# A change to a kernel

A Trainium2 kernel in Tile for eight cores. Each change is traced through the code before it is run; then its result is given, and at the end why.

## The inputs

From the reference program:

~~~python
kernel_name = 'mk_xattn_seq_d1_seqx_r4_c0a098'
~~~

The reference program's inputs, by name, type and shape, before any split over the cores:

~~~text
x: bfloat16 [2, 1024, 256]
ctx_768: bfloat16 [2, 154, 192]
L0_xattn_ln1_g: bfloat16 [256]
L0_xattn_ln1_b: bfloat16 [256]
L0_xattn_ln2_g: bfloat16 [256]
L0_xattn_ln2_b: bfloat16 [256]
L0_xattn_ln3_g: bfloat16 [256]
L0_xattn_ln3_b: bfloat16 [256]
L0_xattn_sa_wq: bfloat16 [256, 1024]
L0_xattn_sa_wk: bfloat16 [256, 1024]
L0_xattn_sa_wv: bfloat16 [256, 1024]
L0_xattn_sa_wo: bfloat16 [1024, 256]
L0_xattn_sa_bo: bfloat16 [256]
L0_xattn_ca_wq: bfloat16 [256, 1024]
L0_xattn_ca_wk: bfloat16 [192, 1024]
L0_xattn_ca_wv: bfloat16 [192, 1024]
L0_xattn_ca_wo: bfloat16 [1024, 256]
L0_xattn_ca_bo: bfloat16 [256]
L0_xattn_ff_w1: bfloat16 [256, 2048]
L0_xattn_ff_b1: bfloat16 [2048]
L0_xattn_ff_w2: bfloat16 [1024, 256]
L0_xattn_ff_b2: bfloat16 [256]
~~~

## The kernel

This version passes the check below. Lines that stand in the diff are not repeated here, as marked.

~~~python
import contextlib
import functools
import concourse.bass as bass
from concourse import masks, mybir
from concourse.kernels.custom_comms.operand import DstId, remote_transfer
from concourse.libnrt import (
    TRN2_NUM_CORES_PER_NODE,
    PhysicalAddress,
    get_dma_mask_from_physical,
    logical_to_physical_core_id,
)
BF = mybir.dt.bfloat16
F32 = mybir.dt.float32
ACT = mybir.ActivationFunctionType
ALU = mybir.AluOpType
NODE = TRN2_NUM_CORES_PER_NODE
CHIP = [list(range(8))]
EPS = 1e-5
NH = 16
VW = 65
KW = 512
CW = KW + 2 * 4 * VW
def input_shard_spec():
    return {
        "x": ("core_a", ("core_b", "hbm"), None),
        "ctx_768": ("core_a", None, None),
    }
@functools.cache
def phys_table(node):
    return tuple(logical_to_physical_core_id(lg, node, trn_type="TRN2") for lg in range(NODE))
@functools.cache
def routes(node, lg, targets):
    ps = phys_table(node)
    per = min(16, min(bin(get_dma_mask_from_physical(ps[lg], ps[t])).count("1") for t in targets)) // len(targets)
    taken, out = 0, []
    for t in targets:
        free = get_dma_mask_from_physical(ps[lg], ps[t]) & ~taken
        mine = [e for e in range(16) if free >> e & 1][:per]
        assert len(mine) == per
        m = sum(1 << e for e in mine)
        taken |= m
        out.append((t, m))
    return tuple(out)
def arms_n():
    return NODE if phys_table(0) == phys_table(1) else 4 * NODE
def send_to(node, lg, targets, sem, src, dst_of):
    ps = phys_table(node)
    res = []
    for t, m in routes(node, lg, targets):
        pa = PhysicalAddress.from_phys(ps[t])
        res.append(
            remote_transfer(
                dst_ids=[DstId(rid=pa.rid, pnc=pa.pnc)],
                dma_engine_mask=m,
                remote_sem=sem,
                src=src,
                dst=dst_of(t),
            )
        )
    return res
def kernel(tc, ins, outs):
# ... lines 62 to 106 stand in the diff
        nc.gpsimd.memset(neghalf[:], -0.5)
# ... lines 108 to 118 stand in the diff
            nc.vector.bn_aggr(out=mv[:], in_=st[:])
            ve = wp.tile([128, 1], F32, tag="ve", name="ve")
            nc.vector.tensor_scalar(out=ve[:], in0=mv[:, 1:2], scalar1=EPS, scalar2=None, op0=ALU.add)
            rs = wp.tile([128, 1], F32, tag="rs", name="rs")
            nc.gpsimd.tensor_tensor(out=rs[:], in0=ve[:], in1=neghalf[:], op=ALU.pow)
            xh = wp.tile([128, 256], BF, tag="xh", name="xh")
# ... lines 125 to 357 stand in the diff
~~~

## The check

Each version is built for the chip and then run in the instruction-level simulator with its race detector on. The run must end, and the outputs must be finite and agree with the reference within bounds. A version can fail by a data race, a semaphore race, a deadlock, NaN or inf, wrong values, a read of memory that it has not written, or a refusal by the build. The simulator fills memory that was never written with NaN and refuses most reads of bytes that still belong to an earlier tile. Tile gives a tile its slot at its first write; tiles of one tag take their slots in the order in which the code first writes them, while other ready work may be reordered; a deadlock over slots is found when the kernel is built. The race detector takes semaphore waits and drains, with what follows from them, as order. Queue order serves between TensorE's matmuls and transposes, except in the row-tile case below; on another engine it does not order a compute instruction's write after an earlier compute instruction's read, whatever the distance. It also counts as data races, when nothing orders them, two engines on one PSUM bank and 32-partition quadrant, reads included; two matmuls from different row tiles of one tiling mode into one bank and quadrant; and two Pool instructions in which different Q7 cores both read or both write the same 16 partitions, the cores being counted from each operand's start partition. A wait on an engine's compute instruction covers its earlier compute instructions. Most reads of SBUF or PSUM bytes last written under another tensor's name are refused, padding included.

## Change 1, to the kernel above

~~~diff
--- before.py
+++ after.py
@@ -62,45 +62,59 @@
     nc = tc.nc
     I = {k.replace("L0_xattn_", ""): v for k, v in ins.items()}
     out = outs[0]
+    SYNC = mybir.DependencyInfo(mybir.DependencyClass.Sync, mybir.DependencyReason.DATA)
+    ENG = mybir.EngineType
     with (
         tc.sbuf_pool(name="const", bufs=1) as cp,
         tc.sbuf_pool(name="work", bufs=3) as wp,
         tc.psum_pool(name="psc", bufs=2) as pss,
-        tc.psum_pool(name="psm", bufs=4) as psm,
+        tc.psum_pool(name="psa", bufs=2) as psa,
+        tc.psum_pool(name="psm", bufs=2) as psm,
         contextlib.ExitStack() as stack,
     ):
         x_sb = cp.tile([128, 2, 256], BF, name="x_sb")
         nc.sync.dma_start(out=x_sb[:], in_=I["x"].rearrange("o (t p) d -> p (o t) d", p=128))
-        vec = cp.tile([28, 128], BF, name="vec")
-        for i, n in enumerate(("ln1_g", "ln1_b", "ln2_g", "ln2_b", "ln3_g", "ln3_b")):
-            nc.scalar.dma_start(out=vec[2 * i : 2 * i + 2, :], in_=I[n].rearrange("(a b) -> a b", b=128))
-        nc.scalar.dma_start(out=vec[12:28, :], in_=I["ff_b1"].rearrange("(a b) -> a b", b=128))
-        wqkv = cp.tile([128, 4, 3, 2, 256], BF, name="wqkv")
-        for c in range(4):
-            for j, n in enumerate(("sa_wq", "sa_wk", "sa_wv")):
-                nc.sync.dma_start(
-                    out=wqkv[:, c, j],
-                    in_=I[n].rearrange("(k p) n -> p k n", p=128)[:, :, c * 256 : c * 256 + 256],
-                )
+        vec1 = cp.tile([4, 128], BF, name="vec1")
+        for i, n in enumerate(("ln1_g", "ln1_b")):
+            nc.scalar.dma_start(out=vec1[2 * i : 2 * i + 2, :], in_=I[n].rearrange("(a b) -> a b", b=128))
+        wqkv = cp.tile([128, 3, 2, 1024], BF, name="wqkv")
+        WQ = ("sa_wk", "sa_wq", "sa_wv")
+        for lo, hi in ((0, 256), (256, 1024)):
+            for j, n in enumerate(WQ):
+                nc.sync.dma_start(out=wqkv[:, j, :, lo:hi], in_=I[n].rearrange("(k p) n -> p k n", p=128)[:, :, lo:hi])
         ctx_sb = cp.tile([77, 2, 192], BF, name="ctx_sb")
-        nc.sync.dma_start(out=ctx_sb[:], in_=I["ctx_768"].rearrange("o (t p) d -> p (o t) d", p=77))
         cwk = cp.tile([96, 2, 1024], BF, name="cwk")
-        nc.sync.dma_start(out=cwk[:], in_=I["ca_wk"].rearrange("(k p) n -> p k n", p=96))
         cwv = cp.tile([96, 2, 1024], BF, name="cwv")
-        nc.sync.dma_start(out=cwv[:], in_=I["ca_wv"].rearrange("(k p) n -> p k n", p=96))
+        vec2 = cp.tile([24, 128], BF, name="vec2")
         bo = cp.tile([128, 3, 256], BF, name="bo")
-        for j, n in enumerate(("sa_bo", "ca_bo", "ff_b2")):
-            nc.sync.dma_start(out=bo[:, j], in_=I[n][:].unsqueeze(0).to_broadcast([128, 256]))
         wo = cp.tile([128, 8, 256], BF, name="wo")
-        nc.sync.dma_start(out=wo[:], in_=I["sa_wo"].rearrange("(k p) n -> p k n", p=128))
         cwq = cp.tile([128, 2, 1024], BF, name="cwq")
-        nc.sync.dma_start(out=cwq[:], in_=I["ca_wq"].rearrange("(k p) n -> p k n", p=128))
         cwo = cp.tile([128, 8, 256], BF, name="cwo")
-        nc.sync.dma_start(out=cwo[:], in_=I["ca_wo"].rearrange("(k p) n -> p k n", p=128))
         w1 = cp.tile([128, 2, 2048], BF, name="w1")
-        nc.sync.dma_start(out=w1[:], in_=I["ff_w1"].rearrange("(k p) n -> p k n", p=128))
         w2 = cp.tile([128, 8, 256], BF, name="w2")
-        nc.sync.dma_start(out=w2[:], in_=I["ff_w2"].rearrange("(k p) n -> p k n", p=128))
+        def late_loads(after):
+            dmas = [
+                (ctx_sb[:], I["ctx_768"].rearrange("o (t p) d -> p (o t) d", p=77)),
+                (cwk[:], I["ca_wk"].rearrange("(k p) n -> p k n", p=96)),
+                (cwv[:], I["ca_wv"].rearrange("(k p) n -> p k n", p=96)),
+            ]
+            for i, n in enumerate(("ln2_g", "ln2_b", "ln3_g", "ln3_b")):
+                dmas.append((vec2[2 * i : 2 * i + 2, :], I[n].rearrange("(a b) -> a b", b=128)))
+            dmas.append((vec2[8:24, :], I["ff_b1"].rearrange("(a b) -> a b", b=128)))
+            for j, n in enumerate(("sa_bo", "ca_bo", "ff_b2")):
+                dmas.append((bo[:, j], I[n][:].unsqueeze(0).to_broadcast([128, 256])))
+            dmas += [
+                (wo[:], I["sa_wo"].rearrange("(k p) n -> p k n", p=128)),
+                (cwq[:], I["ca_wq"].rearrange("(k p) n -> p k n", p=128)),
+                (cwo[:], I["ca_wo"].rearrange("(k p) n -> p k n", p=128)),
+                (w1[:], I["ff_w1"].rearrange("(k p) n -> p k n", p=128)),
+                (w2[:], I["ff_w2"].rearrange("(k p) n -> p k n", p=128)),
+            ]
+            for o, i in dmas:
+                d = nc.sync.dma_start(out=o, in_=i)
+                tc.add_manual_dep(d.ins, after.ins.name, SYNC, reason="after the exchange starts")
+        warm = cp.tile([128, 512], BF, name="warm")
+        nc.vector.memset(warm[:], 0.0)
         ident = cp.tile([128, 128], BF, name="ident")
         masks.make_identity(nc, ident[:])
         neghalf = cp.tile([128, 1], F32, name="neghalf")
@@ -108,11 +122,13 @@
         nc.scalar.preload_act_table(ACT.Exp)
         def ps1(shape, dt=F32):
             return psm.tile(shape, dt, tag="m", name="m")
-        vps = ps1([128, 28], BF)
-        nc.tensor.transpose(vps[:], vec[:], ident[0:28, 0:28])
-        vecT = cp.tile([128, 28], F32, name="vecT")
-        nc.vector.tensor_copy(out=vecT[:], in_=vps[:])
-        def layernorm_T(src, gi, hT, col):
+        def pacc():
+            return psa.tile([128, 512], F32, tag="acc", name="acc")
+        def psc():
+            return pss.tile([128, 2, 512], F32, tag="sc", name="sc")
+        vec1T = cp.tile([128, 4], F32, name="vec1T")
+        vec2T = cp.tile([128, 24], F32, name="vec2T")
+        def ln_stats(src, name):
             st = wp.tile([128, 6], F32, tag="st", name="st")
             nc.vector.bn_stats(out=st[:], in_=src)
             mv = wp.tile([128, 2], F32, tag="mv", name="mv")
@@ -125,233 +141,349 @@
             nc.vector.tensor_scalar(
                 out=xh[:], in0=src, scalar1=mv[:, 0:1], scalar2=rs[:], op0=ALU.subtract, op1=ALU.mult
             )
+            return xh
+        def ln_T(xh, g, b, hT, col, act=False):
             tp = ps1([128, 2, 128], BF)
             for k in range(2):
                 nc.tensor.transpose(tp[:, k], xh[:, k * 128 : k * 128 + 128], ident[:])
             for k in range(2):
-                nc.vector.tensor_scalar(
-                    out=hT[:, k, col : col + 128], in0=tp[:, k],
-                    scalar1=vecT[:, gi + k : gi + k + 1], scalar2=vecT[:, gi + 2 + k : gi + 3 + k],
-                    op0=ALU.mult, op1=ALU.add,
-                )
-        hT = cp.tile([128, 2, 256], BF, name="hT")
-        for t in range(2):
-            layernorm_T(x_sb[:, t], 0, hT, t * 128)
-        xb = cp.tile([128, 2, 256], F32, name="xb")
-        for t in range(2):
-            nc.gpsimd.tensor_tensor(out=xb[:, t], in0=x_sb[:, t], in1=bo[:, 0], op=ALU.add)
+                o = hT[:, k, col : col + 128]
+                if act:
+                    nc.scalar.activation(out=o, in_=tp[:, k], func=ACT.Identity, scale=g[:, k : k + 1], bias=b[:, k : k + 1])
+                else:
+                    nc.vector.tensor_scalar(out=o, in0=tp[:, k], scalar1=g[:, k : k + 1], scalar2=b[:, k : k + 1],
+                                            op0=ALU.mult, op1=ALU.add)
         qT = [cp.tile([128, 2, 256], BF, name=f"qT{c}") for c in range(4)]
         kv = [cp.tile([128, CW], BF, name=f"kv{c}") for c in range(4)]
         kvr = [cp.tile([128, 3, CW], BF, name=f"kvr{c}") for c in range(4)]
         gath = [cp.tile([128, 7, 256], BF, name=f"gath{t}") for t in range(2)]
+        hT = cp.tile([128, 2, 256], BF, name="hT")
         def kv_views(ap):
             kt = ap[:, 0:KW].rearrange("p (r n) -> p r n", r=2)
             va = ap[:, KW:CW].rearrange("p (t h e) -> p t h e", t=2, h=4)
             return kt, va
         for c in range(4):
-            kt, va = kv_views(kv[c])
-            nc.gpsimd.memset(va[:, :, :, 64:65], 1.0)
-        for t in range(2):
-            nc.gpsimd.memset(gath[t][:], 0.0)
-        def project(c):
-            kt, va = kv_views(kv[c])
-            kp = ps1([128, 2, 256])
+            nc.gpsimd.memset(kv_views(kv[c])[1][:, :, :, 64:65], 1.0)
+        v2 = cp.tile([77, 2, NH, VW], BF, name="v2")
+        nc.gpsimd.memset(v2[:, :, :, 64:65], 1.0)
+        def proj_k(c, j=0, dst=None, eng=None):
+            kp = ps1([128, 2, 256]) if j == 0 else pacc()[:].rearrange("p (r n) -> p r n", r=2)
             for r in range(2):
                 for k in range(2):
-                    nc.tensor.matmul(kp[:, r], lhsT=wqkv[:, c, 1, k, r * 128 : r * 128 + 128], rhs=hT[:, k],
+                    lo = c * 256 + r * 128
+                    nc.tensor.matmul(kp[:, r], lhsT=wqkv[:, j, k, lo : lo + 128], rhs=hT[:, k],
                                      start=(k == 0), stop=(k == 1))
-            nc.vector.tensor_copy(out=kt, in_=kp[:])
+            if j == 0:
+                nc.vector.tensor_copy(out=kv_views(kv[c])[0], in_=kp[:])
+            elif c == 0:
+                nc.scalar.copy(out=qT[c][:], in_=kp[:])
+            else:
+                nc.vector.tensor_copy(out=qT[c][:], in_=kp[:])
+        def proj_v(c):
+            va = kv_views(kv[c])[1]
             vp = ps1([128, 2, 256])
             for t in range(2):
                 for k in range(2):
-                    nc.tensor.matmul(vp[:, t], lhsT=hT[:, k, t * 128 : t * 128 + 128], rhs=wqkv[:, c, 2, k],
-                                     start=(k == 0), stop=(k == 1))
-            nc.scalar.copy(out=va[:, :, :, 0:64], in_=vp[:].rearrange("p t (h e) -> p t h e", h=4))
-            qp = ps1([128, 2, 256])
-            for r in range(2):
-                for k in range(2):
-                    nc.tensor.matmul(qp[:, r], lhsT=wqkv[:, c, 0, k, r * 128 : r * 128 + 128], rhs=hT[:, k],
-                                     start=(k == 0), stop=(k == 1))
-            nc.vector.tensor_copy(out=qT[c][:], in_=qp[:])
-        for c in range(4):
-            project(c)
-        cc = stack.enter_context(
-            tc.collective(replica_groups=CHIP, shared_outs=[k[:] for k in kvr + gath], sems=6)
-        )
-        if True:
-            for c in range(4):
-                for arm in tc.SwitchCoreId([mybir.EngineType.Pool], n=arms_n()):
-                    lg, node = arm.logical, arm.node_id_4 & 1
-                    base = lg - lg % 4
-                    targets = tuple(base + (lg + d) % 4 for d in (1, 2, 3))
-                    cc.remote_dma_fused(
-                        send_to(node, lg, targets, cc.sems[c].sem, kv[c][:],
-                                lambda t: kvr[c][:, (lg - t - 1) % 4])
-                    )
-                cc.wait_inc(cc.sems[c], 15, acquire=[kvr[c][:]])
+                    nc.tensor.matmul(vp[:, t], lhsT=hT[:, k, t * 128 : t * 128 + 128],
+                                     rhs=wqkv[:, 2, k, c * 256 : c * 256 + 256], start=(k == 0), stop=(k == 1))
+            src = vp[:].rearrange("p t (h e) -> p t h e", h=4)
+            if c == 0:
+                return nc.vector.tensor_copy(out=va[:, :, :, 0:64], in_=src)
+            return nc.scalar.copy(out=va[:, :, :, 0:64], in_=src)
         ctxT = cp.tile([96, 2, 154], BF, name="ctxT")
-        cps = ps1([96, 2, 2, 78], BF)
-        for k in range(2):
-            for t in range(2):
-                nc.tensor.transpose(cps[:, k, t, 0:77], ctx_sb[:, t, k * 96 : k * 96 + 96], ident[0:77, 0:77])
-        nc.vector.tensor_copy(out=ctxT[:].rearrange("p k (t n) -> p k t n", t=2), in_=cps[:, :, :, 0:77])
         k2T = cp.tile([128, 8, 154], BF, name="k2T")
-        for j0, n in ((0, 3), (3, 3), (6, 2)):
+        def f_vec2():
+            vps = ps1([128, 24], BF)
+            nc.tensor.transpose(vps[:], vec2[:], ident[0:24, 0:24])
+            nc.vector.tensor_copy(out=vec2T[:], in_=vps[:])
+        def f_ctxT():
+            cps = ps1([96, 2, 2, 78], BF)
+            for k in range(2):
+                for t in range(2):
+                    nc.tensor.transpose(cps[:, k, t, 0:77], ctx_sb[:, t, k * 96 : k * 96 + 96], ident[0:77, 0:77])
+            nc.vector.tensor_copy(out=ctxT[:].rearrange("p k (t n) -> p k t n", t=2), in_=cps[:, :, :, 0:77])
+        def f_k2(j0, n):
             kp = ps1([128, 3, 154])
             for j in range(n):
                 for k in range(2):
                     nc.tensor.matmul(kp[:, j], lhsT=cwk[:, k, (j0 + j) * 128 : (j0 + j) * 128 + 128],
                                      rhs=ctxT[:, k], start=(k == 0), stop=(k == 1))
             nc.vector.tensor_copy(out=k2T[:, j0 : j0 + n], in_=kp[:, 0:n])
-        v2 = cp.tile([77, 2, NH, VW], BF, name="v2")
-        nc.gpsimd.memset(v2[:, :, :, 64:65], 1.0)
-        for t in range(2):
-            for h in range(2):
-                vp = ps1([77, 512])
-                for k in range(2):
-                    nc.tensor.matmul(vp[:], lhsT=ctxT[:, k, t * 77 : t * 77 + 77], rhs=cwv[:, k, h * 512 : h * 512 + 512],
-                                     start=(k == 0), stop=(k == 1))
-                nc.vector.tensor_copy(out=v2[:, t, h * 8 : h * 8 + 8, 0:64],
-                                      in_=vp[:].rearrange("p (h e) -> p h e", e=64))
-        def finish_heads(acc, nheads, o_bf, oT, head0):
-            a = acc[:, 0 : nheads * VW].rearrange("p (h e) -> p h e", e=VW)
-            r = wp.tile([128, 4], F32, tag="r", name="r")
-            nc.vector.reciprocal(out=r[:, 0:nheads], in_=a[:, :, 64])
-            nc.vector.tensor_tensor(
-                out=o_bf[:, 0 : nheads * 64].rearrange("p (h e) -> p h e", e=64),
-                in0=a[:, :, 0:64],
-                in1=r[:, 0:nheads].unsqueeze(2).to_broadcast([128, nheads, 64]),
-                op=ALU.mult,
+        def f_v2(t, h):
+            vp = ps1([77, 512])
+            for k in range(2):
+                nc.tensor.matmul(vp[:], lhsT=ctxT[:, k, t * 77 : t * 77 + 77], rhs=cwv[:, k, h * 512 : h * 512 + 512],
+                                 start=(k == 0), stop=(k == 1))
+            nc.vector.tensor_copy(out=v2[:, t, h * 8 : h * 8 + 8, 0:64],
+                                  in_=vp[:].rearrange("p (h e) -> p h e", e=64))
+        class Chunk:
+            def __init__(self, qsel, ksel, vsel, part, oT, c):
+                self.q, self.k, self.v, self.part, self.oT, self.c = qsel, ksel, vsel, part, oT, c
+                self.acc = None
+                self.pts = {}
+            def qk(self, u, items):
+                n = len(items)
+                part = self.part
+                sc = psc()
+                for s, (r, kt) in enumerate(items):
+                    for hh in range(2):
+                        lo = hh * 64
+                        nc.tensor.matmul(sc[0:part, hh, s * 128 : s * 128 + 128],
+                                         lhsT=self.k(r, kt)[lo : lo + 64], rhs=self.q(r)[lo : lo + 64],
+                                         start=True, stop=True)
+                pt = wp.tile([128, 2, 512], BF, tag="pt", name="pt", bufs=12)
+                nc.scalar.activation(out=pt[0:part], in_=sc[0:part], func=ACT.Exp, scale=0.125)
+                self.pts[u] = (pt, items)
+            def pv(self, u, last=False):
+                first = self.acc is None
+                if first:
+                    self.acc = pacc()
+                pt, items = self.pts.pop(u)
+                for s, (r, kt) in enumerate(items):
+                    for hh in range(2):
+                        idx = r * 2 + hh
+                        nc.tensor.matmul(self.acc[:, idx * VW : idx * VW + VW],
+                                         lhsT=pt[0 : self.part, hh, s * 128 : s * 128 + 128], rhs=self.v(r, kt, hh),
+                                         start=first, stop=last and s >= len(items) - 2, skip_group_check=True)
+                        first = False
+            def norm(self):
+                a = self.acc[:, 0 : 4 * VW].rearrange("p (h e) -> p h e", e=VW)
+                rr = wp.tile([128, 4], F32, tag="r", name="r")
+                nc.vector.reciprocal(out=rr[:], in_=a[:, :, 64])
+                self.o = wp.tile([128, 256], BF, tag="o", name="o")
+                nc.vector.tensor_tensor(
+                    out=self.o[:].rearrange("p (h e) -> p h e", e=64), in0=a[:, :, 0:64],
+                    in1=rr[:].unsqueeze(2).to_broadcast([128, 4, 64]), op=ALU.mult,
+                )
+            def trans(self):
+                tp = ps1([128, 2, 128], BF)
+                for j in range(2):
+                    nc.tensor.transpose(tp[:, j], self.o[:, j * 128 : j * 128 + 128], ident[:])
+                nc.vector.tensor_copy(out=self.oT[:, 2 * self.c : 2 * self.c + 2], in_=tp[:])
+        def self_chunk(t, c, oT):
+            def src(kt):
+                return kv_views(kv[c][:] if kt < 2 else kvr[c][:, kt // 2 - 1])
+            return Chunk(
+                lambda r: qT[c][:, r, t * 128 : t * 128 + 128],
+                lambda r, kt: src(kt)[0][:, r, (kt % 2) * 128 : (kt % 2) * 128 + 128],
+                lambda r, kt, hh: src(kt)[1][:, kt % 2, r * 2 + hh],
+                128, oT, c,
             )
-            tp = ps1([128, 2, 128], BF)
-            for j in range(2):
-                nc.tensor.transpose(tp[:, j], o_bf[:, j * 128 : j * 128 + 128], ident[:])
-            nc.vector.tensor_copy(out=oT[:, head0 // 2 : head0 // 2 + 2], in_=tp[:])
-        def attend(items, part, accs, started, qsel, ksel, vsel):
-            n = len(items)
-            sc = pss.tile([128, 2, 512], F32, tag="sc", name="sc")
-            for s, (p, kt) in enumerate(items):
-                for hh in range(2):
-                    lo = hh * 64
-                    nc.tensor.matmul(sc[0:part, hh, s * 128 : s * 128 + 128],
-                                     lhsT=ksel(p, kt)[lo : lo + 64], rhs=qsel(p)[lo : lo + 64],
-                                     start=True, stop=True)
-            pt = wp.tile([128, 2, 512], BF, tag="pt", name="pt", bufs=4)
-            if n == 4:
-                nc.scalar.activation(out=pt[0:part], in_=sc[0:part], func=ACT.Exp, scale=0.125)
-            else:
-                nc.scalar.activation(out=pt[0:part, :, 0 : n * 128], in_=sc[0:part, :, 0 : n * 128], func=ACT.Exp, scale=0.125)
-            for s, (p, kt) in enumerate(items):
-                for hh in range(2):
-                    key, idx, last = accs[p][0], (p % 2) * 2 + hh, kt == accs[p][1]
-                    nc.tensor.matmul(key[:, idx * VW : idx * VW + VW],
-                                     lhsT=pt[0:part, hh, s * 128 : s * 128 + 128], rhs=vsel(p, kt, hh),
-                                     start=(id(key) not in started), stop=last, skip_group_check=True)
-                    started.add(id(key))
-        def self_attention(t, oT):
-            def qsel(p):
-                return qT[p // 2][:, p % 2, t * 128 : t * 128 + 128]
-            def src(p, kt):
-                c = p // 2
-                if kt < 2:
-                    return kv_views(kv[c])
-                return kv_views(kvr[c][:, kt // 2 - 1])
-            def ksel(p, kt):
-                return src(p, kt)[0][:, p % 2, (kt % 2) * 128 : (kt % 2) * 128 + 128]
-            def vsel(p, kt, hh):
-                return src(p, kt)[1][:, kt % 2, (p % 2) * 2 + hh]
-            for c in range(4):
-                acc = ps1([128, 512])
-                accs = {p: (acc, 7) for p in (2 * c, 2 * c + 1)}
-                started = set()
-                items = [(2 * c + r, kt) for kt in range(8) for r in range(2)]
-                for u in range(4):
-                    attend(items[4 * u : 4 * u + 4], 128, accs, started, qsel, ksel, vsel)
-                o_bf = wp.tile([128, 256], BF, tag="o", name="o")
-                finish_heads(acc, 4, o_bf, oT, 4 * c)
-        def cross_attention(t, q2T, oT):
-            def qsel(p):
-                return q2T[:, p]
-            def ksel(p, kt):
-                return k2T[:, p, kt * 77 : kt * 77 + 77]
-            def vsel(p, kt, hh):
-                return v2[:, kt, 2 * p + hh]
-            for c in range(4):
-                acc = ps1([128, 512])
-                accs = {p: (acc, 1) for p in (2 * c, 2 * c + 1)}
-                attend([(2 * c + r, kt) for kt in range(2) for r in range(2)], 77, accs, set(), qsel, ksel, vsel)
-                o_bf = wp.tile([128, 256], BF, tag="o", name="o")
-                finish_heads(acc, 4, o_bf, oT, 4 * c)
+        def cross_chunk(c, q2T, oT):
+            return Chunk(
+                lambda r: q2T[:, 2 * c + r],
+                lambda r, kt: k2T[:, 2 * c + r, kt * 77 : kt * 77 + 77],
+                lambda r, kt, hh: v2[:, kt, 4 * c + 2 * r + hh],
+                77, oT, c,
+            )
         def out_proj(oT, w, res, dst):
             ps = ps1([128, 256])
             for j in range(8):
                 nc.tensor.matmul(ps[:], lhsT=oT[:, j], rhs=w[:, j], start=(j == 0), stop=(j == 7))
             nc.vector.tensor_tensor(out=dst, in0=ps[:], in1=res, op=ALU.add)
-        def middle(t):
-            oT = wp.tile([128, 8, 128], BF, tag="oT", name="oT", bufs=2)
-            self_attention(t, oT)
-            x1 = wp.tile([128, 256], F32, tag="x1", name="x1", bufs=2)
-            out_proj(oT, wo, xb[:, t], x1[:])
-            x1b = wp.tile([128, 256], F32, tag="x1b", name="x1b", bufs=2)
-            nc.gpsimd.tensor_tensor(out=x1b[:], in0=x1[:], in1=bo[:, 1], op=ALU.add)
-            h2T = wp.tile([128, 2, 128], BF, tag="h2T", name="h2T", bufs=2)
-            layernorm_T(x1[:], 4, h2T, 0)
-            q2T = wp.tile([128, 8, 128], BF, tag="q2T", name="q2T", bufs=2)
-            for g in range(2):
-                qp = ps1([128, 4, 128])
+        def T(shape, dt, name):
+            return [cp.tile(shape, dt, name=f"{name}{t}") for t in range(2)]
+        xb, x1, x1b, x2, x2b = (T([128, 256], F32, n) for n in ("xb", "x1", "x1b", "x2", "x2b"))
+        oT, oT2, q2T, fT = (T([128, 8, 128], BF, n) for n in ("oT", "oT2", "q2T", "fT"))
+        h2T, h3T = (T([128, 2, 128], BF, n) for n in ("h2T", "h3T"))
+        y = T([128, 256], BF, "y")
+        ge = [cp.tile([128, 8, 128], F32, name=f"ge{t}") for t in range(2)]
+        def p_out1(t):
+            nc.gpsimd.tensor_tensor(out=xb[t][:], in0=x_sb[:, t], in1=bo[:, 0], op=ALU.add)
+            out_proj(oT[t], wo, xb[t][:], x1[t][:])
+        xh2, xh3 = {}, {}
+        def p_ln2a(t):
+            xh2[t] = ln_stats(x1[t][:], "2")
+            nc.gpsimd.tensor_tensor(out=x1b[t][:], in0=x1[t][:], in1=bo[:, 1], op=ALU.add)
+        def p_ln2b(t):
+            ln_T(xh2[t], vec2T[:, 0:2], vec2T[:, 2:4], h2T[t], 0)
+        def p_q2(t, g):
+            qp = ps1([128, 4, 128])
+            for j in range(4):
+                for k in range(2):
+                    nc.tensor.matmul(qp[:, j], lhsT=cwq[:, k, (4 * g + j) * 128 : (4 * g + j) * 128 + 128],
+                                     rhs=h2T[t][:, k], start=(k == 0), stop=(k == 1))
+            nc.vector.tensor_copy(out=q2T[t][:, 4 * g : 4 * g + 4], in_=qp[:])
+        def p_out2(t):
+            out_proj(oT2[t], cwo, x1b[t][:], x2[t][:])
+        def p_ln3a(t):
+            xh3[t] = ln_stats(x2[t][:], "3")
+            nc.gpsimd.tensor_tensor(out=x2b[t][:], in0=x2[t][:], in1=bo[:, 2], op=ALU.add)
+        def p_ln3b(t):
+            ln_T(xh3[t], vec2T[:, 4:6], vec2T[:, 6:8], h3T[t], 0)
+        fps = {}
+        def p_ff1(t, g):
+            ps = psc()
+            for half, off in ((0, 1024), (1, 0)):
                 for j in range(4):
+                    m = off + (4 * g + j) * 128
                     for k in range(2):
-                        nc.tensor.matmul(qp[:, j], lhsT=cwq[:, k, (4 * g + j) * 128 : (4 * g + j) * 128 + 128],
-                                         rhs=h2T[:, k], start=(k == 0), stop=(k == 1))
-                nc.vector.tensor_copy(out=q2T[:, 4 * g : 4 * g + 4], in_=qp[:])
-            oT2 = wp.tile([128, 8, 128], BF, tag="oT2", name="oT2", bufs=2)
-            cross_attention(t, q2T, oT2)
-            x2 = wp.tile([128, 256], F32, tag="x2", name="x2", bufs=2)
-            out_proj(oT2, cwo, x1b[:], x2[:])
-            x2b = wp.tile([128, 256], F32, tag="x2b", name="x2b", bufs=2)
-            nc.gpsimd.tensor_tensor(out=x2b[:], in0=x2[:], in1=bo[:, 2], op=ALU.add)
-            h3T = wp.tile([128, 2, 128], BF, tag="h3T", name="h3T", bufs=2)
-            layernorm_T(x2[:], 8, h3T, 0)
-            return x2b, h3T
-        def ffn(t, x2b, h3T):
-            fT = wp.tile([128, 8, 128], BF, tag="fT", name="fT", bufs=2)
-            for g in range(2):
-                gp = ps1([128, 4, 128])
-                ap = ps1([128, 4, 128])
-                for dst, off in ((gp, 1024), (ap, 0)):
-                    for j in range(4):
-                        m = off + (4 * g + j) * 128
-                        for k in range(2):
-                            nc.tensor.matmul(dst[:, j], lhsT=w1[:, k, m : m + 128], rhs=h3T[:, k],
-                                             start=(k == 0), stop=(k == 1))
-                ge = wp.tile([128, 4, 128], F32, tag="ge", name="ge", bufs=2)
-                for j in range(4):
-                    m = 4 * g + j
-                    nc.scalar.activation(out=ge[:, j], in_=gp[:, j], func=ACT.Gelu, bias=vecT[:, 20 + m : 21 + m])
-                    nc.vector.scalar_tensor_tensor(out=fT[:, m], in0=ap[:, j], scalar=vecT[:, 12 + m : 13 + m],
-                                                   in1=ge[:, j], op0=ALU.add, op1=ALU.mult)
+                        nc.tensor.matmul(ps[:, half, j * 128 : j * 128 + 128], lhsT=w1[:, k, m : m + 128],
+                                         rhs=h3T[t][:, k], start=(k == 0), stop=(k == 1))
+            fps[t, g] = ps
+        def p_gelu(t, g):
+            ps = fps[t, g]
+            for j in range(4):
+                m = 4 * g + j
+                nc.scalar.activation(out=ge[t][:, m], in_=ps[:, 0, j * 128 : j * 128 + 128], func=ACT.Gelu,
+                                     bias=vec2T[:, 16 + m : 17 + m])
+                nc.vector.scalar_tensor_tensor(out=fT[t][:, m], in0=ps[:, 1, j * 128 : j * 128 + 128],
+                                               scalar=vec2T[:, 8 + m : 9 + m], in1=ge[t][:, m],
+                                               op0=ALU.add, op1=ALU.mult)
+        def p_ff2(t):
             ps = ps1([128, 256])
             for m in range(8):
-                nc.tensor.matmul(ps[:], lhsT=fT[:, m], rhs=w2[:, m], start=(m == 0), stop=(m == 7))
-            y = cp.tile([128, 256], BF, name=f"y{t}")
-            nc.vector.tensor_tensor(out=y[:], in0=ps[:], in1=x2b[:], op=ALU.add)
-            return y
-        def gather(t, y):
-            if True:
-                for arm in tc.SwitchCoreId([mybir.EngineType.Pool], n=arms_n()):
-                    lg, node = arm.logical, arm.node_id_4 & 1
-                    r, root = lg % 8, lg - lg % 8
-                    if r:
+                nc.tensor.matmul(ps[:], lhsT=fT[t][:, m], rhs=w2[:, m], start=(m == 0), stop=(m == 7))
+            nc.vector.tensor_tensor(out=y[t][:], in0=ps[:], in1=x2b[t][:], op=ALU.add)
+        LOC = [(r, kt) for kt in range(2) for r in range(2)]
+        REM = [[(r, kt) for kt in (2 * i, 2 * i + 1) for r in range(2)] for i in (1, 2, 3)]
+        S = {(t, c): self_chunk(t, c, oT[t]) for t in range(2) for c in range(4)}
+        X = {(t, c): cross_chunk(c, q2T[t], oT2[t]) for t in range(2) for c in range(4)}
+        for t in range(2):
+            nc.gpsimd.memset(gath[t][:], 0.0)
+        cc = stack.enter_context(
+            tc.collective(replica_groups=CHIP, shared_outs=[k[:] for k in kvr + gath], sems=6)
+        )
+        order = tc.manual_schedule(engines={ENG.PE, ENG.Activation})
+        with order:
+            wps = psc()
+            for i in range(9):
+                nc.tensor.matmul(wps[:, 0], lhsT=warm[:, 0:128], rhs=warm[:], start=True, stop=True)
+            vps = ps1([128, 4], BF)
+            nc.tensor.transpose(vps[:], vec1[:], ident[0:4, 0:4])
+            nc.vector.tensor_copy(out=vec1T[:], in_=vps[:])
+            xh = [ln_stats(x_sb[:, t], "1") for t in range(2)]
+            ln_T(xh[0], vec1T[:, 0:2], vec1T[:, 2:4], hT, 0)
+            ln_T(xh[1], vec1T[:, 0:2], vec1T[:, 2:4], hT, 128, act=True)
+            gate = None
+            pend = []
+            for c in range(4):
+                for part in range(3):
+                    if part == 0:
+                        proj_k(c)
+                    elif part == 1:
+                        proj_k(c, 1)
+                    else:
+                        g = proj_v(c)
+                        if c == 2:
+                            gate = g
+                        pend += [(0, c), (1, c)]
+                    if part != 1 and (c or part == 2) and part != 2 and pend:
+                        k = pend.pop(0)
+                        S[k].qk(0, LOC)
+                    elif part == 2 and c and pend:
+                        k = pend.pop(0)
+                        S[k].qk(0, LOC)
+            for k in pend:
+                S[k].qk(0, LOC)
+        late_loads(gate)
+        for arm in tc.SwitchCoreId([ENG.Pool], n=arms_n()):
+            lg, node = arm.logical, arm.node_id_4 & 1
+            base = lg - lg % 4
+            targets = tuple(base + (lg + d) % 4 for d in (1, 2, 3))
+            for c in range(4):
+                cc.remote_dma_fused(
+                    send_to(node, lg, targets, cc.sems[c].sem, kv[c][:], lambda t: kvr[c][:, (lg - t - 1) % 4])
+                )
+        for c in range(4):
+            cc.wait_inc(cc.sems[c], 15, acquire=[kvr[c][:]])
+        fill0 = [f_ctxT, f_vec2] + [lambda j=j, n=n: f_k2(j, n) for j, n in ((0, 3), (3, 3), (6, 2))]
+        fill0 += [lambda t=t, h=h: f_v2(t, h) for t in range(2) for h in range(2)]
+        fill1 = [lambda: p_out1(0), lambda: p_ln2a(0), None, None, lambda: p_ln2b(0), lambda: p_q2(0, 0), lambda: p_q2(0, 1)]
+        fills = {(0, 1, 1): fill0, (1, 1, 1): fill1}
+        with tc.manual_schedule(engines={ENG.PE, ENG.Activation}):
+            units = [(t, c, u) for t in range(2) for c in range(4) for u in (1, 2, 3)]
+            queue = []
+            trans = []
+            def finish_unit(i):
+                t, c, u = units[i]
+                ch = S[t, c]
+                if u == 1:
+                    ch.pv(0)
+                ch.pv(u, last=(u == 3))
+                if u == 3:
+                    ch.norm()
+                    trans.append((i + 1, ch))
+                while trans and trans[0][0] <= i:
+                    trans.pop(0)[1].trans()
+            for i, (t, c, u) in enumerate(units):
+                S[t, c].qk(u, REM[u - 1])
+                queue += fills.pop((t, c, u), [])
+                if i >= 2:
+                    finish_unit(i - 2)
+                if queue:
+                    f = queue.pop(0)
+                    if f:
+                        f()
+            for f in queue:
+                if f:
+                    f()
+            X[0, 0].qk(0, LOC)
+            finish_unit(len(units) - 2)
+            X[0, 1].qk(0, LOC)
+            finish_unit(len(units) - 1)
+            def cross_done(t, c):
+                X[t, c].pv(0, last=True)
+                X[t, c].norm()
+            cross_done(0, 0)
+            X[0, 2].qk(0, LOC)
+            for _, ch in trans:
+                ch.trans()
+            p_out1(1)
+            p_ln2a(1)
+            cross_done(0, 1)
+            X[0, 3].qk(0, LOC)
+            X[0, 0].trans()
+            cross_done(0, 2)
+            X[0, 1].trans()
+            cross_done(0, 3)
+            X[0, 2].trans()
+            p_ln2b(1)
+            p_q2(1, 0)
+            p_q2(1, 1)
+            X[0, 3].trans()
+            X[1, 0].qk(0, LOC)
+            X[1, 1].qk(0, LOC)
+            p_out2(0)
+            p_ln3a(0)
+            cross_done(1, 0)
+            X[1, 2].qk(0, LOC)
+            cross_done(1, 1)
+            X[1, 3].qk(0, LOC)
+            X[1, 0].trans()
+            p_ln3b(0)
+            cross_done(1, 2)
+            X[1, 1].trans()
+            cross_done(1, 3)
+            p_ff1(0, 0)
+            p_gelu(0, 0)
+            X[1, 2].trans()
+            p_ff1(0, 1)
+            p_gelu(0, 1)
+            X[1, 3].trans()
+            p_out2(1)
+            p_ln3a(1)
+            p_ff2(0)
+            p_ln3b(1)
+            for g in range(2):
+                p_ff1(1, g)
+                p_gelu(1, g)
+            p_ff2(1)
+        def gather(t):
+            for arm in tc.SwitchCoreId([ENG.Pool], n=arms_n()):
+                lg, node = arm.logical, arm.node_id_4 & 1
+                r, root = lg % 8, lg - lg % 8
+                if r:
+                    for tt in t:
                         cc.remote_dma_fused(
-                            send_to(node, lg, (root,), cc.sems[4 + t].sem, y[:], lambda _: gath[t][:, r - 1])
+                            send_to(node, lg, (root,), cc.sems[4 + tt].sem, y[tt][:], lambda _: gath[tt][:, r - 1])
                         )
-                    else:
-                        cc.wait_entry_barrier(synchronizes=[gath[t][:]])
-                        cc.wait_inc(cc.sems[4 + t], 3 * 16 + 4 * 8, acquire=[gath[t][:]])
-            o = out.rearrange("b (c t p) d -> t p (b c) d", t=2, p=128)[t]
-            nc.sync.dma_start(out=o[:, 0], in_=y[:])
-            nc.sync.dma_start(out=o[:, 1:8], in_=gath[t][:])
-        mids = [middle(t) for t in range(2)]
-        ys = [ffn(t, *mids[t]) for t in range(2)]
-        for t in range(2):
-            gather(t, ys[t])
+                else:
+                    cc.wait_entry_barrier(synchronizes=[gath[tt][:] for tt in t])
+                    for tt in t:
+                        cc.wait_inc(cc.sems[4 + tt], 3 * 16 + 4 * 8, acquire=[gath[tt][:]])
+            for tt in t:
+                o = out.rearrange("b (c t p) d -> t p (b c) d", t=2, p=128)[tt]
+                nc.sync.dma_start(out=o[:, 0], in_=y[tt][:])
+                nc.sync.dma_start(out=o[:, 1:8], in_=gath[tt][:])
+        gather((0, 1))
~~~

### Trace

1. Hunks in order.
 - Setup: adds `SYNC`, `ENG`, and pool `psa` bufs=2; `psm` goes from 4 to 2.
 - Loads: `vec` splits into `vec1` [4,128] and `vec2` [24,128]; `wqkv` becomes [128,3,2,1024]; most loads move into `late_loads(after)` with manual deps; `warm` is new.
 - Layer norm: split into `ln_stats` and `ln_T`, the latter with a ScalarE form.
 - Projections: `proj_k`, `proj_v`; context work becomes `f_*` closures.
 - Attention: `Chunk` with `qk`, `pv`, `norm`, `trans`; tag `pt` has bufs=12; long-lived tiles are in `cp`.
 - Schedule: two `manual_schedule` blocks for PE and Activation; one switch carries four sends, then four `wait_inc`; one `gather((0, 1))`.

2. PSUM space. `sc` is [128,2,512] F32, 2 banks × 2 = 4; `acc` 1 × 2 = 2; `m` 1 × 2 = 2. The total is 8 of 8 banks.

3. SBUF growth. `pt` is 12 × 2048 = 24576 bytes. The five F32 pairs take 10240, `oT`/`oT2`/`q2T`/`fT` 16384, `ge` 8192, `kvr` 24768, `kv` 8256, `gath` 7168, and the weights with `wqkv` about 41 KiB. The sum is roughly 160 KiB, well below about 208 KiB.

4. Vector indices. `vec1` rows 0-1 are ln1_g and 2-3 ln1_b, matching `vec1T[:, 0:2]` and `[:, 2:4]`. `vec2` rows 0-1 and 2-3 are ln2, 4-5 and 6-7 ln3, and 8-23 ff_b1. The value half uses `8 + m` and the gate half `16 + m`, m to 7, so the last column is 23. These agree with the old 12 + m and 20 + m less the removed 4.

5. `wqkv` order is `("sa_wk", "sa_wq", "sa_wv")`. `proj_k(c)` takes j=0, `proj_k(c, 1)` takes j=1, `proj_v` takes index 2. Columns `c * 256 + r * 128` reach 1023. Both column ranges load before use.

6. Are all eight local score tiles made, after their operands? At c=0 part 2, `pend` gains (0,0),(1,0), and neither branch fires. At c=1, part 0 pops (0,0) and part 2 pops (1,0) after appending (0,1),(1,1). c=2 pops (0,1),(1,1). c=3 pops (0,2),(1,2). The tail loop does (0,3),(1,3). Each pop follows that chunk's K and Q projections.

7. Can `pt` run out under a fixed PE and ACT order? Eight local tiles are live, and units add one each while `finish_unit(i - 2)` consumes behind. At i=2, before finishing unit 0, 8 + 3 = 11 are live, below 12. At i=3, `finish_unit(1)` has not yet run: unit 0 and local (0,0) are gone, leaving 7 + 3 = 10. Would a rotating slot be a problem? Local (1,0) lives until `finish_unit(12)`; the slots come from a free pool, so any released one serves.

8. Other tags in code order. `sc`: each `qk` is followed by its Exp; `p_ff1(0, 0)` is followed by `p_gelu(0, 0)`, so at most one tile is unfinished in code order. `acc`: a chunk holds one from `pv(0)` to `norm()`, and the next begins after. `m`: every `ps1` is drained right after. `o`: at the self/cross join S(1,3) and X(0,0) are live, later two cross tiles; 3 suffice. `xh`: at most two live. No circular wait appears, since PE and ACT share one code order and the DVE consumers precede the next need.

9. Transposes and `oT`. Unit 11 is (0,3,3); it finishes at i=13 and appends key 12, and `finish_unit(12)` at i=14 transposes it. `fill1` starts at unit (1,1,1), i=15, so `p_out1(0)` reads a complete `oT[0]`. `fill0` has 9 items, i=3 to 11, so the queue is empty by then. `fill1` has 7 items, i=15 to 21, ending with `p_q2(0, 1)`, before `X[0, 0].qk`. Unit 23 appends key 24, which `for _, ch in trans` handles before `p_out1(1)`. All four X(0,·) transposes precede `p_out2(0)`; X(1,3)'s precedes `p_out2(1)`.

10. Accumulation. The first `pv` matmul has start=True on the bank; the other three column groups find clear bits and overwrite, and later ones add. The Trainium skill's PSUM page allows this when one `first_mm` is issued per bank and the groups use disjoint columns. Columns are idx × 65, idx 0 to 3, 260 floats. Stops fall on s=2 and 3, both r and both hh. Remote items cover kt 2 to 7, local 0 and 1.

11. PSUM collisions. In `qk`, row tile 0 writes `sc[:, 0]` and row tile 64 writes `sc[:, 1]`, separate banks; slot reuse follows the Exp. The warm matmuls use all 128 rows, another tiling mode, and precede any `qk`. In `p_gelu`, ScalarE reads bank half 0 and VectorE half 1. Each `ln_T` tile is read by one engine, DVE or ACT, so no bank is shared by two readers.

12. Unwritten bytes. `sc[0:77]` is filled across 4 × 128 columns in both halves before Exp. `kv` is complete: 512 K columns, 64 V columns per head, and column 64 by memset. `v2` likewise. `cps` leaves its 78th column unread.

13. Manual deps: `tc.add_manual_dep(d.ins, after.ins.name, SYNC, ...)` has the dependent first, the prerequisite second. `gate` is the ScalarE copy of `proj_v(2)`, which needs no late load, so no cycle forms. Late loads are traced before `f_ctxT`, `f_vec2`, and `p_out1` read them.

14. Exchange. Each arm sends four chunks on `cc.sems[c]`; three senders × 5 engines gives 15, as awaited. Would Pool block before sending? All four sends are in the switch written before the four waits, and the sent `kv` needs nothing from remote. How the builder places a wait against a switch is not printed. The two `gather` sends use sems 4 and 5, with separate totals 3 × 16 + 4 × 8; the root waits for the entry barrier over both `gath` tiles. `gath` memsets precede `cc`.

15. New operands: ScalarE Identity with [128,1] F32 scale and bias from PSUM bf16 into SBUF is legal; a PSUM read may be bf16 at its element alignment. Pool additions read only SBUF.

16. Weighing: no step leads to a failure. The riskiest access is the twelve-slot `pt` under fixed PE/ACT order, closed by `finish_unit(i - 2)` keeping 11 live. Residual doubt lies in the builder's handling of `manual_schedule` and the merged switch. The forecast is that the version passes.

Verdict before the run: it passes the check (chance of passing: 75 in 100).

### Result

The version passed the check.

## Why change 1 passed

A near version read memory that it had not written, or went out of bounds:

~~~text
concourse.bass_interp.WorkerFailure: Worker process crashed during simulation: 1 (exit code 1), 2 (exit code 1), 3 (exit code 1), 4 (exit code 1), 5 (exit code 1), 6 (exit code 1), 7 (exit code 1), 8 (exit code 1)
Worker 1 raised RuntimeError: Attempt to read data for sbuf tensor oT0_176 (id: 52) accessed memory that's uninitialized
(The other workers' errors are in this exception's `raised`, and on stderr.)
~~~

From that version to this one:

~~~diff
--- before.py
+++ after.py
@@ -340,9 +340,9 @@
         S = {(t, c): self_chunk(t, c, oT[t]) for t in range(2) for c in range(4)}
         X = {(t, c): cross_chunk(c, q2T[t], oT2[t]) for t in range(2) for c in range(4)}
+        for t in range(2):
+            nc.gpsimd.memset(gath[t][:], 0.0)
         cc = stack.enter_context(
             tc.collective(replica_groups=CHIP, shared_outs=[k[:] for k in kvr + gath], sems=6)
         )
-        for t in range(2):
-            nc.gpsimd.memset(gath[t][:], 0.0)
         order = tc.manual_schedule(engines={ENG.PE, ENG.Activation})
         with order:
@@ -391,5 +391,5 @@
         fill0 += [lambda t=t, h=h: f_v2(t, h) for t in range(2) for h in range(2)]
         fill1 = [lambda: p_out1(0), lambda: p_ln2a(0), None, None, lambda: p_ln2b(0), lambda: p_q2(0, 0), lambda: p_q2(0, 1)]
-        fills = {(0, 1, 1): fill0, (1, 0, 2): fill1}
+        fills = {(0, 1, 1): fill0, (1, 1, 1): fill1}
         with tc.manual_schedule(engines={ENG.PE, ENG.Activation}):
             units = [(t, c, u) for t in range(2) for c in range(4) for u in (1, 2, 3)]
@@ -404,5 +404,5 @@
                 if u == 3:
                     ch.norm()
-                    trans.append((i + 2, ch))
+                    trans.append((i + 1, ch))
                 while trans and trans[0][0] <= i:
                     trans.pop(0)[1].trans()
~~~

The easiest place to break is the filler work that reads `oT[0]`. `out_proj` reads `oT[:, j]` for j 0 to 7, and columns 6 and 7 come only from the `trans()` of chunk (0,3).

That chunk's last unit is number 11. `finish_unit(i - 2)` reaches it at i=13, and `trans.append((i + 1, ch))` gives key 12, so `finish_unit(12)` transposes it at i=14. `fills = {(0, 1, 1): fill0, (1, 1, 1): fill1}` queues `p_out1(0)` at unit 15. The nine items of `fill0` end at i=11, so it runs at i=15, after the write.

In the near version `(1, 0, 2): fill1` is unit 13, and the queue was empty, so `p_out1(0)` was issued at i=13. Key 13 put the transpose at i=15. The message names `oT0_176`, read uninitialized; columns 6 and 7 are the likely bytes.

Key 12 alone would not save it: `finish_unit(11)` tests `trans[0][0] <= i` with i=11. The later filler place would do even with key 13, since `finish_unit(13)` runs at i=15 before the pop (not run). The rule is from the code and message: a tile's read must be written in program order after its last producer, because dependencies follow accesses already traced.

On a chip. No chip run of this version is shown, and a pass in the simulator leaves that open.

The trace in hindsight. The forecast was right. Step 9 decided it: unit 11 finishes at i=13, its transpose is at i=14, and `p_out1(0)` is at i=15. Recounted, these hold.

Step 3 is false: "the weights with wqkv about 41 KiB". `wqkv` is 12288 bytes, `w1` 8192, and six tiles of 4096 make 24576, in all 45056 bytes, 44 KiB.

Step 14 left open whether Pool blocks on the four waits. By default `cc.wait_inc` executes nothing and holds no engine; later accesses to the acquired `kvr` wait. The doubt in step 16 about `manual_schedule` and the merged switch is settled for this build and simulation by the pass.

To carry over. When filler work is queued into a software-pipelined loop, compute the trip at which each filler runs and the trip at which its last input is written, counting the pipeline lag and any deferred transpose.
